# A change to a kernel

A Trainium2 kernel in raw Bass. Each change is traced through the code before it is run; then its result is given, and at the end why.

## The inputs

From the reference program:

~~~python
kernel_name = 'mk_gnn_preln_d2_gnn_r64_0e9eaa'
~~~

The reference program's inputs, by name, type and shape:

~~~text
x: float32 [100000, 128]
src: int32 [50000]
dst: int32 [50000]
edge_attr_4: float32 [50000, 4]
L0_gnn_bases_W: float32 [4, 128, 16]
L0_gnn_comb_W: float32 [128, 128]
L0_gnn_comb_b: float32 [128]
L0_gnn_bias: float32 [128]
L1_gnn_ln1_g: float32 [128]
L1_gnn_ln1_b: float32 [128]
L1_gnn_Wq: float32 [128, 128]
L1_gnn_bq: float32 [128]
L1_gnn_Wk: float32 [128, 128]
L1_gnn_bk: float32 [128]
L1_gnn_Wv: float32 [128, 128]
L1_gnn_bv: float32 [128]
L1_gnn_We: float32 [4, 128]
L1_gnn_Wskip: float32 [128, 128]
L1_gnn_bskip: float32 [128]
L1_gnn_Wbeta: float32 [384, 1]
L1_gnn_ln2_g: float32 [128]
L1_gnn_ln2_b: float32 [128]
L1_gnn_W1: float32 [128, 512]
L1_gnn_b1: float32 [512]
L1_gnn_W2: float32 [512, 128]
L1_gnn_b2: float32 [128]
~~~

## The kernel

This version passes the check below. Parts that the changes do not touch are left out, as marked.

~~~python
from contextlib import ExitStack
import concourse.bass as bass
from concourse import mybir
ALU = mybir.AluOpType
ACT = mybir.ActivationFunctionType
F32 = mybir.dt.float32
F16 = mybir.dt.float16
BF16 = mybir.dt.bfloat16
I32 = mybir.dt.int32
AX_X = mybir.AxisListType.X
P = 128
TILES = 4
GROUP = P * TILES
C = 128
# ... lines 15 to 20 stand in the diff
MIX = BASES * AGGS
AGG_ORDER = (1, 0, 3, 2)
HEADS1 = 4
D1 = C // HEADS1
EDGE_C = 4
# ... lines 26 to 50 stand in the diff
    return ap.rearrange("p a b -> p (a b)")
def spread(ap, n):
    return ap.rearrange("p (a o) -> p a o", o=1).to_broadcast([ap.shape[0], ap.shape[1], n])
def over(ap, n):
    return ap.rearrange("p (o a) -> p o a", o=1).to_broadcast([ap.shape[0], n, ap.shape[1]])
class Scope:
# ... lines 57 to 59 left out
    def sb(self, name, shape, dt=F32):
        return self.ctx.enter_context(self.nc.sbuf_tensor(f"{self.tag}_{name}", list(shape), dt))
    def ps(self, name, shape, dt=F32):
        return self.ctx.enter_context(self.nc.psum_tensor(f"{self.tag}_ps_{name}", list(shape), dt))
    def sem(self, name):
        self.sems.append(self.ctx.enter_context(self.nc.semaphore(f"{self.tag}_{name}")))
        return self.sems[-1]
    def clear(self):
        for sem in self.sems:
# ... lines 69 to 72 left out
def prepare(nc, shape, keep, dram, src, dst):
    N, E, GE, GN = shape
    HB = GN // 2
    with ExitStack() as ctx:
# ... lines 77 to 88 left out
        begin = m.sb("begin", [GE, GROUP])
        zero_row = m.sb("zero_row", [GE, GROUP])
        begin_row = m.sb("begin_row", [1, GE + 1])
        factor = m.sb("factor", [GE, 2, GROUP])
        parts = m.sb("parts", [P, 2, TILES * GE])
# ... lines 94 to 103 left out
        s_id, s_iota, s_ramp, s_chain = m.sem("id"), m.sem("iota"), m.sem("ramp"), m.sem("chain")
        s_last, s_carry, s_runs, s_runroot = m.sem("last"), m.sem("carry"), m.sem("runs"), m.sem("runroot")
        s_same, s_cols, s_turned, s_parts = m.sem("same"), m.sem("cols"), m.sem("turned"), m.sem("parts")
        s_hot, s_hist, s_counts, s_root = m.sem("hot"), m.sem("hist"), m.sem("counts"), m.sem("root")
        s_dinv, s_store, s_node, s_taken = m.sem("dinv"), m.sem("store"), m.sem("node"), m.sem("taken")
# ... lines 109 to 154 left out
        def _(v):
            done = [0]
            def chain(instruction):
                done[0] += 1
                instruction.then_inc(s_chain, 1)
                v.wait_ge(s_chain, done[0])
# ... lines 161 to 221 left out
            v.wait_ge(s_root, 1)
            v.reciprocal(dinv[:, :, :], dinv[:, :, :]).then_inc(s_dinv, 1)
            for j in range(TILES):
# ... lines 225 to 228 left out
                v.tensor_scalar(keep["lonew"][:, j, :], taken, 0.0, float(EPS) ** 0.5, ALU.is_equal, ALU.mult).then_inc(s_taken, 1)
        @block.tensor
        def _(pe):
            ident = keep["ident"]
            pe.wait_ge(s_id, 2)
            pe.wait_ge(s_last, 1)
            pe.transpose(turned[0][0:1, 0:GE], begin[:, GROUP - 1:GROUP], ident[0:GE, 0:GE]).then_inc(s_carry, 1)
            pe.wait_ge(s_last, 2)
            pe.transpose(turned[1][0:GE, 0:1], begin_row[:, 0:GE], ident[0:1, 0:1]).then_inc(s_carry, 1)
# ... lines 238 to 259 left out
class Chain:
    def __init__(self, eng, sem, steps):
        self.eng, self.sem, self.steps = eng, sem, steps
    def start(self, g):
        self.at = g * self.steps
    def __call__(self, instruction):
# ... lines 266 to 279 stand in the diff
                                  op0=ALU.mult, op1=ALU.add)
def index_of(keep, GE, kinds, g):
    a, b = kinds
    return keep["index"][:, a:b, :].rearrange("p k (j g) -> p (k j) g", g=GE)[:, :, bass.ds(g, 1)]
def edges0(nc, shape, keep, dram, x, bases_W, comb_W, comb_b):
    N, E, GE, GN = shape
    with ExitStack() as ctx:
# ... lines 287 to 292 left out
        ones = m.sb("ones", [1, P])
        gidx = m.sb("gidx", [P, 2, 2 * TILES], I32)
        sidx = m.sb("sidx", [P, 2, TILES], I32)
        rows = m.sb("rows", [P, 2, 2 * TILES, C])
        scale = m.sb("scale", [P, 2, TILES])
        same = m.sb("same", [P, 2, GROUP])
        barrier = m.sb("barrier", [P, 2, GROUP])
        stats = m.sb("stats", [P, 2 * TILES, 6])
        tmp = m.sb("tmp", [P, 4, 2 * TILES])
        mean = m.sb("mean", [P, 2, 2 * TILES])
        var = m.sb("var", [P, 2, 2 * TILES])
        root = m.sb("root", [P, 2, 2 * TILES])
        rstd = m.sb("rstd", [P, 2 * TILES])
        normed = m.sb("normed", [P, 2, 2 * TILES, C])
# ... lines 307 to 309 left out
        square = m.sb("square", [BD, 2, GROUP])
        value = m.sb("value", [P, GROUP])
        factor = m.sb("factor", [P, 2, GROUP])
# ... lines 313 to 322 left out
        p_turn = m.ps("turn", [P, 2, GROUP])
# ... lines 324 to 328 left out
        s_weights, s_ready = m.sem("weights"), m.sem("ready")
        s_gidx, s_sidx, s_issue = m.sem("gidx"), m.sem("sidx"), m.sem("issue")
        s_rows = [m.sem(f"rows{i}") for i in range(2)]
# ... lines 332 to 334 left out
        s_moment, s_var, s_root, s_rstd, s_norm = (m.sem(n) for n in ("moment", "var", "root", "rstd", "norm"))
        s_turn, s_hT, s_wide, s_bases, s_scales, s_mix = (m.sem(n) for n in ("turn", "hT", "wide", "bases", "scales", "mix"))
        s_twin, s_top, s_sub, s_exp, s_barrier = (m.sem(n) for n in ("twin", "top", "sub", "exp", "barrier"))
        s_factor = [m.sem(f"factor{i}") for i in range(2)]
        s_scan, s_mean, s_meansq, s_varb, s_std = (m.sem(n) for n in ("scan", "mean", "meansq", "varb", "std"))
        s_aggs, s_sum, s_prod, s_reduced, s_mixsum, s_out = (m.sem(n) for n in ("aggs", "sum", "prod", "reduced", "mixsum", "out"))
        s_go = m.sem("go")
# ... lines 342 to 393 left out
            def roots(g, slot, turn):
                act.wait_ge(s_var, g + 1)
                act.activation(root[:, slot, :], var[:, slot, :], ACT.Sqrt, bias=keep["eps"][:, :]).then_inc(s_root, 1)
# ... lines 397 to 436 left out
            def row_moments(g, slot, turn):
                moment.start(g)
                v.wait_ge(s_rows[slot], 128 * (turn + 1))
                moments(v, moment, rows[:, slot], stats, tmp, mean[:, slot, :], var[:, slot, :]).then_inc(s_var, 1)
            def normalise(g, slot, turn):
                v.wait_ge(s_root, g + 1)
                v.reciprocal(rstd[:, :], root[:, slot, :]).then_inc(s_rstd, 1)
                if after(g, 2):
                    v.wait_ge(s_turn, g - 1)
                v.wait_ge(s_rstd, g + 1)
                for k in range(2 * TILES):
                    last = v.tensor_scalar(normed[:, slot, k, :], rows[:, slot, k, :], mean[:, slot, k:k + 1], rstd[:, k:k + 1],
                                           ALU.subtract, ALU.mult)
                last.then_inc(s_norm, 1)
# ... lines 451 to 490 left out
            def finish(g, slot, turn):
                v.wait_ge(s_sum, 3 * g + 3)
                v.reciprocal(mixsum[:, :], mixsum[:, :]).then_inc(s_mixsum, 1)
                v.wait_ge(s_mixsum, g + 1)
                v.wait_ge(s_reduced, 4 * (g + 1))
                if after(g, 2):
                    v.wait_ge(s_scatter[slot], 64 * turn)
                v.tensor_tensor(outrow[:, slot, :, :].rearrange("p j (h d) -> p (j h) d", h=HEADS0),
                                p_out[:, :, :].rearrange("p j (h d) -> p (j h) d", h=HEADS0), spread(mixsum[:, :], D0),
                                ALU.mult).then_inc(s_out, 1)
# ... lines 501 to 552 left out
def nodes0(nc, shape, keep, dram, x, bases_W, comb_W, comb_b, bias):
    N, E, GE, GN = shape
# ... lines 555 to 563 left out
        ones = m.sb("ones", [1, P])
        rows = m.sb("rows", [P, 2, TILES, C])
        mixed = m.sb("mixed", [P, 2, TILES, C])
        stats = m.sb("stats", [P, TILES, 6])
        tmp = m.sb("tmp", [P, 4, TILES])
        mean = m.sb("mean", [P, 2, TILES])
        var = m.sb("var", [P, 2, TILES])
        root = m.sb("root", [P, 2, TILES])
        rstd = m.sb("rstd", [P, TILES])
        normed = m.sb("normed", [P, 2, TILES, C])
# ... lines 574 to 580 left out
        residual = m.sb("residual", [P, 2, TILES, C])
        part = m.sb("part", [P, TILES, C])
        x1 = m.sb("x1", [P, 2, TILES, C])
        p_turn = m.ps("turn", [P, GROUP])
# ... lines 585 to 587 left out
        s_weights, s_ready = m.sem("weights"), m.sem("ready")
        s_rows = [m.sem(f"rows{i}") for i in range(2)]
        s_mixed = [m.sem(f"mixed{i}") for i in range(2)]
        s_store = [m.sem(f"store{i}") for i in range(2)]
        s_moment, s_var, s_root, s_rstd, s_norm = (m.sem(n) for n in ("moment", "var", "root", "rstd", "norm"))
        s_turn, s_hT, s_mix, s_top, s_sub, s_exp = (m.sem(n) for n in ("turn", "hT", "mix", "top", "sub", "exp"))
        s_sum, s_prod, s_reduced, s_small, s_part, s_x1 = (m.sem(n) for n in ("sum", "prod", "reduced", "small", "part", "x1"))
        s_added, s_residual = m.sem("added"), m.sem("residual")
        s_go = m.sem("go")
# ... lines 597 to 633 left out
            def roots(g, slot, turn):
                act.wait_ge(s_var, g + 1)
                act.activation(root[:, slot, :], var[:, slot, :], ACT.Sqrt, bias=keep["eps"][:, :]).then_inc(s_root, 1)
# ... lines 637 to 657 left out
            def row_moments(g, slot, turn):
                moment.start(g)
                v.wait_ge(s_rows[slot], 16 * (turn + 1))
                moments(v, moment, rows[:, slot], stats, tmp, mean[:, slot, :], var[:, slot, :]).then_inc(s_var, 1)
            def normalise(g, slot, turn):
                v.wait_ge(s_root, g + 1)
                v.reciprocal(rstd[:, :], root[:, slot, :]).then_inc(s_rstd, 1)
                if after(g, 2):
                    v.wait_ge(s_turn, g - 1)
                v.wait_ge(s_rstd, g + 1)
                for k in range(TILES):
                    last = v.tensor_scalar(normed[:, slot, k, :], rows[:, slot, k, :], mean[:, slot, k:k + 1], rstd[:, k:k + 1],
                                           ALU.subtract, ALU.mult)
                last.then_inc(s_norm, 1)
# ... lines 672 to 740 left out
def edges1(nc, shape, keep, dram, edge_attr, ln_g, ln_b, wts, biases, We):
    N, E, GE, GN = shape
    K = 2 * TILES
    names = ("k", "v", "q")
    with ExitStack() as ctx:
# ... lines 746 to 749 left out
        bias = m.sb("bias", [C, 3])
        norm = m.sb("norm", [C, 2])
# ... lines 752 to 755 left out
        rows = m.sb("rows", [P, 2, K, C])
# ... lines 757 to 759 left out
        stats = m.sb("stats", [P, K, 6])
        tmp = m.sb("tmp", [P, 4, K])
        mean = m.sb("mean", [P, 2, K])
        var = m.sb("var", [P, 2, K])
        root = m.sb("root", [P, 2, K])
        rstd = m.sb("rstd", [P, K])
        mean2 = m.sb("mean2", [P, K])
        var2 = m.sb("var2", [P, 2, K])
        square = m.sb("square", [P, K])
        root2 = m.sb("root2", [P, 2, K])
        factor = m.sb("factor", [P, K])
        rectified = m.sb("rectified", [P, K, C])
        normed = m.sb("normed", [P, 2, K, C])
        xT = m.sb("xT", [P, 2, 2, GROUP])
# ... lines 774 to 786 left out
        p_turn = m.ps("turn", [P, 2, GROUP])
# ... lines 788 to 791 left out
        s_weights, s_ready, s_zero = m.sem("weights"), m.sem("ready"), m.sem("zero")
        s_bias, s_const = m.sem("bias"), m.sem("const")
        s_gidx, s_sidx, s_issue = m.sem("gidx"), m.sem("sidx"), m.sem("issue")
        s_rows = [m.sem(f"rows{i}") for i in range(2)]
# ... lines 796 to 798 left out
        s_moment, s_var, s_root, s_rstd = (m.sem(n) for n in ("moment", "var", "root", "rstd"))
        s_moment2, s_var2, s_root2, s_norm = (m.sem(n) for n in ("moment2", "var2", "root2", "norm"))
        s_turn, s_attrT, s_xT, s_k, s_qv, s_vq, s_qk, s_score = (m.sem(n) for n in ("turn", "attrT", "xT", "k", "qv", "vq", "qk", "score"))
# ... lines 802 to 807 left out
        s_go = m.sem("go")
# ... lines 809 to 863 left out
            def roots(g, slot, turn):
                act.wait_ge(s_var, g + 1)
                act.activation(root[:, slot, :], var[:, slot, :], ACT.Sqrt, bias=keep["eps"][:, :]).then_inc(s_root, 1)
            def roots2(g, slot, turn):
                act.wait_ge(s_var2, g + 1)
                act.activation(root2[:, slot, :], var2[:, slot, :], ACT.Sqrt, bias=keep["eps"][:, :]).then_inc(s_root2, 1)
                act.wait_ge(s_same[slot], 16 * (turn + 1))
                if after(g, 2):
                    act.wait_ge(s_fade, 2 * (g - 1))
                act.activation(barrier[:, slot, :], same[:, slot, :], ACT.Copy, scale=HUGE, bias=-HUGE).then_inc(s_barrier, 1)
# ... lines 874 to 894 left out
        def _(v):
# ... lines 896 to 909 left out
            def row_moments(g, slot, turn):
                moment.start(g)
                v.wait_ge(s_rows[slot], 128 * (turn + 1))
                moments(v, moment, rows[:, slot], stats, tmp, mean[:, slot, :], var[:, slot, :]).then_inc(s_var, 1)
# ... lines 914 to 965 left out
            def finish(g, slot, turn):
# ... lines 967 to 973 left out
                v.tensor_tensor(outrow[:, slot, :, :].rearrange("p j (h d) -> p (j h) d", h=HEADS1),
                                p_numer[:, :, :].rearrange("p j (h d) -> p (j h) d", h=HEADS1), spread(inverse[:, :], D1), ALU.mult).then_inc(s_out, 1)
            skewed(v, GE, (row_moments, 0), (running_top, 1), (rectify, 0), (accumulate, 1), (normalise, 0), (finish, 1), (score, 0))
        @block.tensor
        def _(pe):
            ident = keep["ident"]
# ... lines 980 to 982 left out
            last.then_inc(s_ready, 1)
            pe.wait_ge(s_ready, 2)
# ... lines 985 to 997 left out
            def turns(g, slot, turn):
# ... lines 999 to 1004 left out
                pe.transpose(p_score[0:TILES * EDGE_C, 0:P], fold(attr[:, slot, :, :]), ident[:, :]).then_inc(s_attrp, 1)
                pe.wait_ge(s_norm, g + 1)
                if after(g, 1):
                    pe.wait_ge(s_xT, g)
                for k in range(K):
                    last = pe.transpose(p_turn[:, k // TILES, (k % TILES) * P:(k % TILES + 1) * P], normed[:, slot, k, :], ident[:, :])
                last.then_inc(s_turn, 1)
            def project(g, slot, turn):
                pe.wait_ge(s_attrT, g + 1)
                pe.wait_ge(s_xT, g + 1)
# ... lines 1015 to 1017 left out
                for i, bank in enumerate((p_k, p_v)):
                    pe.matmul(bank[:, :], weight[:, i, :], xT[:, slot, 0, :], start=True, stop=False)
                    for j in range(TILES):
                        last = pe.matmul(bank[:, j * P:(j + 1) * P], w_edge[:, j, :], attrT[:, slot, :], start=False, stop=(j == TILES - 1))
                last.then_inc(s_k, 1)
                pe.matmul(p_q[:, :], weight[:, 2, :], xT[:, slot, 1, :], start=True, stop=True).then_inc(s_qv, 1)
# ... lines 1024 to 1096 stand in the diff
                return vec.rearrange("(p o) -> p o", o=1)
            def row(vec):
                return vec.rearrange("(o n) -> o n", o=1)
            for tile, source in (
                (skip_raw[:, :], prm["Wskip"]), (w1_raw[:, :], prm["W1"]),
                (w2[:, :, :], prm["W2"].rearrange("(k p) c -> p k c", p=P)),
                (norm[:, 0:1], column(prm["ln1_g"])), (norm[:, 1:2], column(prm["ln1_b"])),
                (norm[:, 2:3], column(prm["ln2_g"])), (norm[:, 3:4], column(prm["ln2_b"])),
                (skip_row[:, :], row(prm["bskip"])), (b2_row[:, :], row(prm["b2"])),
            ):
                sp.dma_start(tile, source).then_inc(s_weights, 16)
            for k in range(CH):
                sp.dma_start(b1_raw[:, k:k + 1], column(prm["b1"][k * P:(k + 1) * P])).then_inc(s_weights, 16)
# ... lines 1110 to 1183 stand in the diff
            def chain(instruction):
# ... lines 1185 to 1249 stand in the diff
                                                  op0=ALU.mult, op1=ALU.add)
                last.then_inc(s_blend, 1)
                v.wait_ge(s_blend, 2 * g + 2)
# ... lines 1253 to 1341 stand in the diff
    assert N % TILES == 0 and GE % 2 == 0 and GN % 2 == 0 and GE <= P and GN <= 2 * P
    shape = (N, E, GE, GN)
    dram = {name: nc.dram_tensor(name, dims, F32).ap() for name, dims in (
        ("mixed", (GN * GROUP, C)), ("attended", (GN * GROUP, C)), ("x1", (GN * GROUP, C)),
        ("same", (GE, GROUP)), ("factor", (GE, 2, GROUP)), ("dinv", (GN * GROUP, 1)))}
    with ExitStack() as ctx:
        def sb(name, dims, dt=F32):
            return ctx.enter_context(nc.sbuf_tensor(name, dims, dt))
        keep = dict(ident=sb("ident", [P, P]), eps=sb("eps", [P, 1]), one=sb("one", [P, 1]),
# ... lines 1351 to 1359 left out
def kernel(**inputs):
# ... lines 1361 to 1371 left out
    result = run_bass_kernel_spmd(nc, [arrays], core_ids=[0])
    return result.results[0]["out_x"]
~~~

## The check

Each version is built for the chip and then run in the instruction-level simulator with its race detector on. The run must end, and the outputs must be finite and agree with the reference within bounds. A version can fail by a data race, a semaphore race, a deadlock, NaN or inf, wrong values, a read of memory that it has not written, or a refusal by the build. The simulator fills memory that was never written with NaN and refuses most reads of bytes that still belong to an earlier tile.

## Change 1, to the kernel above

~~~diff
--- before.py
+++ after.py
@@ -15,6 +15,7 @@
 EPS = 1e-5
 NOWHERE = 1 << 20
 HUGE = 3.0e38
+INV_E = 0.36787944117144233
 HEADS0, BASES, AGGS = 8, 4, 4
 D0 = C // HEADS0
 BD = BASES * D0
@@ -26,25 +27,24 @@
 HID = 4 * C
 def after(g, n):
     return not isinstance(g, int) or g >= n
-def skewed(eng, count, *stages, peel=0):
+def skewed(eng, count, *stages, peel=0, width=2):
     deepest = max(lag for _, lag in stages)
-    head = 2 * ((deepest + 3) // 2)
-    for t in range(head):
-        for stage, lag in stages:
-            if 0 <= t - lag < count:
-                stage(t - lag, (t - lag) % 2, (t - lag) // 2)
-    pairs = max(0, (count - peel - head) // 2)
-    if pairs:
-        with eng.Fori(0, pairs) as k:
-            for u in range(2):
+    head = width * -(-(deepest + width) // width)
+    steps = max(0, (count - peel - head) // width)
+    def peeled(begin, end):
+        for t in range(begin, end):
+            for stage, lag in stages:
+                if 0 <= t - lag < count:
+                    stage(t - lag, (t - lag) % width, (t - lag) // width)
+    peeled(0, head)
+    if steps:
+        with eng.Fori(0, steps) as k:
+            for u in range(width):
                 for stage, lag in stages:
-                    slot = (u - lag) % 2
-                    turn = k + (head + u - lag - slot) // 2
-                    stage(turn * 2 + slot, slot, turn)
-    for t in range(head + 2 * pairs, count + deepest):
-        for stage, lag in stages:
-            if 0 <= t - lag < count:
-                stage(t - lag, (t - lag) % 2, (t - lag) // 2)
+                    slot = (u - lag) % width
+                    turn = k + (head + u - lag - slot) // width
+                    stage(turn * width + slot, slot, turn)
+    peeled(head + width * steps, count + deepest)
 def row_of(vec):
     return vec.rearrange("(o n) -> o n", o=1).to_broadcast([P, vec.shape[0]])
 def fold(ap):
@@ -266,14 +266,14 @@
         instruction.then_inc(self.sem, 1)
         self.at = self.at + 1
         self.eng.wait_ge(self.sem, self.at)
-def moments(v, chain, rows, stats, tmp, mean, var):
+def moments(v, chain, rows, stats, tmp, mean, var, less=False):
     for k in range(rows.shape[1]):
         last = v.bn_stats(stats[:, k, :], rows[:, k, :])
     chain(last)
     v.tensor_tensor(tmp[:, 0, :], stats[:, :, 1], stats[:, :, 4], ALU.add)
     v.tensor_tensor(tmp[:, 1, :], stats[:, :, 1], stats[:, :, 4], ALU.subtract)
     chain(v.tensor_tensor(tmp[:, 2, :], stats[:, :, 2], stats[:, :, 5], ALU.add))
-    v.tensor_scalar(mean, tmp[:, 0, :], 0.5, None, ALU.mult)
+    v.tensor_scalar(mean, tmp[:, 0, :], -0.5 if less else 0.5, None, ALU.mult)
     chain(v.scalar_tensor_tensor(out=tmp[:, 3, :], in0=tmp[:, 1, :], scalar=0.25, in1=tmp[:, 1, :],
                                  op0=ALU.mult, op1=ALU.mult))
     return v.scalar_tensor_tensor(out=var, in0=tmp[:, 2, :], scalar=1.0 / C, in1=tmp[:, 3, :],
@@ -1024,73 +1024,77 @@
             skewed(pe, GE, (scores, 1), (turn_back, 1), (turns, 0), (project, 0), peel=2)
 def nodes1(nc, shape, keep, dram, prm, out):
     N, E, GE, GN = shape
+    CH = HID // P
     with ExitStack() as ctx:
         m = Scope(nc, ctx, "n1")
         skip_raw = m.sb("skip_raw", [C, C])
-        w_skip = m.sb("w_skip", [C, C])
+        w_skip = m.sb("w_skip", [C, C + 1])
         skip_row = m.sb("skip_row", [1, C])
-        b_skip = m.sb("b_skip", [1, TILES, C])
+        b_skip = m.sb("b_skip", [1, C + 1])
         norm = m.sb("norm", [C, 4])
         beta_rows = m.sb("beta_rows", [P, 3, C])
         beta_out = m.sb("beta_out", [P, C])
         beta_skip = m.sb("beta_skip", [P, C])
         scratch = m.sb("scratch", [P, 2, C])
-        w_gate = m.sb("w_gate", [C, 1])
-        b_gate = m.sb("b_gate", [P, 1])
         w1_raw = m.sb("w1_raw", [C, HID])
         w1 = m.sb("w1", [C, HID])
-        b1_raw = m.sb("b1_raw", [P, HID // P])
-        b1 = m.sb("b1", [P, HID // P])
-        w2 = m.sb("w2", [P, HID // P, C])
+        b1_raw = m.sb("b1_raw", [P, CH])
+        b1 = m.sb("b1", [P, CH])
+        w2 = m.sb("w2", [P, CH, C])
         b2_row = m.sb("b2_row", [1, C])
-        b2 = m.sb("b2", [1, TILES, C])
+        rest = m.sb("rest", [1, 2, C + 1])
+        skip_parts = m.sb("skip_parts", [1, 3, 2, C + 1], BF16)
+        b2_parts = m.sb("b2_parts", [1, 3, TILES, C], BF16)
         ones = m.sb("ones", [1, P])
-        rows = m.sb("rows", [P, 2, TILES, C])
-        attended = m.sb("attended", [P, 2, TILES, C])
-        stats = m.sb("stats", [P, TILES, 6])
-        tmp = m.sb("tmp", [P, 4, TILES])
-        mean, var, root = (m.sb(n, [P, 2, TILES]) for n in ("mean", "var", "root"))
-        rstd = m.sb("rstd", [P, 2, TILES])
-        mean2, square, factor = (m.sb(n, [P, TILES]) for n in ("mean2", "square", "factor"))
-        var2, root2 = (m.sb(n, [P, 2, TILES]) for n in ("var2", "root2"))
+        ones_bf = m.sb("ones_bf", [1, P], BF16)
+        half = m.sb("half", [P, 2 * TILES])
+        base = m.sb("base", [P, TILES])
+        rows = m.sb("rows", [P, 4, TILES, C])
+        attended = m.sb("attended", [P, 4, TILES, C])
+        stats = [m.sb(f"stats{i}", [P, TILES, 6]) for i in range(3)]
+        tmp = [m.sb(f"tmp{i}", [P, 4, TILES]) for i in range(3)]
+        mean, var, var2 = (m.sb(n, [P, 2, TILES]) for n in ("mean", "var", "var2"))
+        lessmean2, lessmean3, var3 = (m.sb(n, [P, 2, TILES]) for n in ("lessmean2", "lessmean3", "var3"))
+        spreads = m.sb("spreads", [P, 2, 2 * TILES])
+        scales = m.sb("scales", [P, 2, 2 * TILES])
+        shift2, shift3, scale3 = (m.sb(n, [P, 2, TILES]) for n in ("shift2", "shift3", "scale3"))
         rectified = m.sb("rectified", [P, 2, TILES, C])
         normed = m.sb("normed", [P, 2, TILES, C])
         xT = m.sb("xT", [P, 2, GROUP])
         weighed = m.sb("weighed", [P, 2, TILES, C])
         h1 = m.sb("h1", [P, 2, TILES, C])
-        logit = m.sb("logit", [P, TILES])
+        logit = m.sb("logit", [P, 2, TILES])
         gate = m.sb("gate", [P, 2, TILES])
         beta = m.sb("beta", [P, TILES])
         differ = m.sb("differ", [P, TILES, C])
         blend = m.sb("blend", [P, TILES, C])
         inner = m.sb("inner", [P, 2, TILES, C])
         residual = m.sb("residual", [P, 2, TILES, C])
-        mean3, var3, root3 = (m.sb(n, [P, 2, TILES]) for n in ("mean3", "var3", "root3"))
-        rstd3 = m.sb("rstd3", [P, TILES])
         normed3 = m.sb("normed3", [P, 2, TILES, C])
         x3T = m.sb("x3T", [P, 2, GROUP])
-        hidden = m.sb("hidden", [P, HID // P, GROUP])
+        hidden = m.sb("hidden", [P, CH, GROUP])
         result = m.sb("result", [P, 2, TILES, C])
         p_turn = m.ps("turn", [P, GROUP])
-        p_skip = m.ps("skip", [P, TILES, C])
-        p_gate = m.ps("gate", [P, GROUP])
+        p_skip = m.ps("skip", [P, 2, GROUP])
         p_turn3 = m.ps("turn3", [P, GROUP])
         p_hid = [m.ps(f"hid{i}", [P, GROUP]) for i in range(2)]
         p_y = [m.ps(f"y{i}", [P, TILES, C]) for i in range(2)]
         s_weights, s_consts, s_prep, s_ready = m.sem("weights"), m.sem("consts"), m.sem("prep"), m.sem("ready")
-        s_rows = [m.sem(f"rows{i}") for i in range(2)]
-        s_att = [m.sem(f"att{i}") for i in range(2)]
+        s_rows = [m.sem(f"rows{i}") for i in range(4)]
+        s_att = [m.sem(f"att{i}") for i in range(4)]
         s_store = [m.sem(f"store{i}") for i in range(2)]
-        s_moment, s_var, s_root, s_rstd = (m.sem(n) for n in ("moment", "var", "root", "rstd"))
-        s_moment2, s_var2, s_root2, s_norm = (m.sem(n) for n in ("moment2", "var2", "root2", "norm"))
+        s_moment, s_moment3, s_var, s_scales, s_shift2, s_norm = (m.sem(n) for n in ("moment", "moment3", "var", "scales", "shift2", "norm"))
         s_turn, s_xT, s_skip, s_weighed, s_h1 = (m.sem(n) for n in ("turn", "xT", "skip", "weighed", "h1"))
-        s_logit, s_gate, s_beta, s_blend, s_inner, s_inner1 = (m.sem(n) for n in ("logit", "gate", "beta", "blend", "inner", "inner1"))
-        s_residual, s_moment3, s_var3, s_root3, s_norm3 = (m.sem(n) for n in ("residual", "moment3", "var3", "root3", "norm3"))
+        s_logit, s_gate, s_beta, s_blend, s_inner = (m.sem(n) for n in ("logit", "gate", "beta", "blend", "inner"))
+        s_residual, s_var3, s_scale3, s_shift3, s_norm3 = (m.sem(n) for n in ("residual", "var3", "scale3", "shift3", "norm3"))
         s_turn3, s_x3T, s_up, s_hidden, s_down, s_result = (m.sem(n) for n in ("turn3", "x3T", "up", "hidden", "down", "result"))
-        s_factor, s_rstd3, s_chain = m.sem("factor"), m.sem("rstd3"), m.sem("chain")
-        CH = HID // P
+        s_chain = m.sem("chain")
         s_go = m.sem("go")
         block = m.block()
+        def skip_tiles(part):
+            return p_skip[:, :, 0:2 * (C + 1)].rearrange("p b (k c) -> p b k c", k=2)[:, :, :, part]
+        def by_bank(tiles):
+            return tiles.rearrange("p (b k) c -> p b k c", b=2)
         @block.sync
         def _(sp):
             def column(vec):
@@ -1110,74 +1114,109 @@
             for k in range(3):
                 sp.dma_start(beta_rows[:, k, :], row_of(prm["Wbeta"][k * C:(k + 1) * C, :].rearrange("n o -> (n o)"))).then_inc(s_weights, 16)
             def load(g, slot, turn):
-                if after(g, 2):
-                    sp.wait_ge(s_moment2, 5 * (g - 1))
-                    sp.sem_inc(s_go, 1)
-                    sp.wait_ge(s_residual, g - 1)
+                if after(g, 4):
+                    sp.wait_ge(s_residual, g - 3)
                     sp.sem_inc(s_go, 1)
                 sp.dma_start(rows[:, slot, :, :], node_rows(dram["x1"], GN * GROUP, g)[0]).then_inc(s_rows[slot], 16)
-                if after(g, 2):
-                    sp.wait_ge(s_blend, 2 * (g - 1))
-                    sp.wait_ge(s_weighed, g - 1)
+                if after(g, 4):
+                    sp.wait_ge(s_blend, 2 * (g - 3))
+                    sp.wait_ge(s_weighed, g - 3)
                     sp.sem_inc(s_go, 1)
                 sp.dma_start(attended[:, slot, :, :], node_rows(dram["attended"], GN * GROUP, g)[0]).then_inc(s_att[slot], 16)
             def store(g, slot, turn):
                 sp.wait_ge(s_result, g + 1)
                 sp.sem_inc(s_go, 1)
                 target, n = node_rows(out, N, g)
-                sp.dma_start(target, result[0:n, slot, :, :]).then_inc(s_store[slot], 16)
-            skewed(sp, GN, (load, 0), (store, 3), peel=2)
+                sp.dma_start(target, result[0:n, slot % 2, :, :]).then_inc(s_store[slot % 2], 16)
+            skewed(sp, GN, (load, 0), (store, 5), peel=2, width=4)
             for i in range(2):
                 sp.wait_ge(s_store[i], 16 * (GN // 2))
         @block.gpsimd
         def _(pool):
+            pool.memset(half[:, :], -0.5)
+            pool.memset(base[:, :], INV_E).then_inc(s_consts, 1)
             pool.wait_ge(s_ready, 1)
+            def scale(g, slot, turn):
+                slot %= 2
+                pool.wait_ge(s_var, g + 1)
+                if after(g, 2):
+                    pool.wait_ge(s_norm, g - 1)
+                pool.tensor_tensor(scales[:, slot, :], spreads[:, slot, :], half[:, :], ALU.pow).then_inc(s_scales, 1)
+                pool.wait_ge(s_scales, g + 1)
+                pool.tensor_tensor(shift2[:, slot, :], lessmean2[:, slot, :], scales[:, slot, TILES:2 * TILES], ALU.mult).then_inc(s_shift2, 1)
+            def gates(g, slot, turn):
+                slot %= 2
+                pool.wait_ge(s_logit, 2 * g + 2)
+                pool.tensor_tensor(gate[:, slot, :], base[:, :], logit[:, slot, :], ALU.pow).then_inc(s_gate, 1)
             def weigh(g, slot, turn):
                 pool.wait_ge(s_att[slot], 16 * (turn + 1))
                 if after(g, 2):
                     pool.wait_ge(s_logit, 2 * (g - 1))
-                pool.tensor_tensor(weighed[:, slot, :, :], attended[:, slot, :, :], over(beta_out[:, :], TILES), ALU.mult).then_inc(s_weighed, 1)
-                pool.wait_ge(s_moment2, 5 * g + 1)
+                pool.tensor_tensor(weighed[:, slot % 2, :, :], attended[:, slot, :, :], over(beta_out[:, :], TILES), ALU.mult).then_inc(s_weighed, 1)
+            def first_norm(g, slot, turn):
+                slot %= 2
                 if after(g, 2):
                     pool.wait_ge(s_inner, g - 1)
-                pool.tensor_tensor(h1[:, slot, :, :], rectified[:, slot, :, :], spread(rstd[:, slot, :], C), ALU.mult).then_inc(s_h1, 1)
+                pool.tensor_tensor(h1[:, slot, :, :], rectified[:, slot, :, :], spread(scales[:, slot, 0:TILES], C), ALU.mult).then_inc(s_h1, 1)
+            def scale_inner(g, slot, turn):
+                slot %= 2
+                pool.wait_ge(s_var3, g + 1)
+                if after(g, 2):
+                    pool.wait_ge(s_norm3, g - 1)
+                pool.tensor_tensor(scale3[:, slot, :], var3[:, slot, :], half[:, 0:TILES], ALU.pow).then_inc(s_scale3, 1)
+                pool.wait_ge(s_scale3, g + 1)
+                pool.tensor_tensor(shift3[:, slot, :], lessmean3[:, slot, :], scale3[:, slot, :], ALU.mult).then_inc(s_shift3, 1)
             def add(g, slot, turn):
                 pool.wait_ge(s_inner, g + 1)
                 if after(g, 2):
                     pool.wait_ge(s_result, g - 1)
-                pool.tensor_tensor(residual[:, slot, :, :], rows[:, slot, :, :], inner[:, slot, :, :], ALU.add).then_inc(s_residual, 1)
-            skewed(pool, GN, (weigh, 0), (add, 1))
+                pool.tensor_tensor(residual[:, slot % 2, :, :], rows[:, slot, :, :], inner[:, slot % 2, :, :], ALU.add).then_inc(s_residual, 1)
+            skewed(pool, GN, (scale, 0), (gates, 1), (first_norm, 0), (weigh, 0), (scale_inner, 1), (add, 1), width=4)
         @block.scalar
         def _(act):
-            def roots(g, slot, turn):
-                act.wait_ge(s_var, g + 1)
-                act.activation(root[:, slot, :], var[:, slot, :], ACT.Sqrt, bias=keep["eps"][:, :]).then_inc(s_root, 1)
-            def roots2(g, slot, turn):
-                act.wait_ge(s_var2, g + 1)
-                act.activation(root2[:, slot, :], var2[:, slot, :], ACT.Sqrt, bias=keep["eps"][:, :]).then_inc(s_root2, 1)
-            def gates(g, slot, turn):
-                act.wait_ge(s_logit, 2 * g + 2)
-                act.activation(gate[:, slot, :], logit[:, :], ACT.Exp, scale=-1.0).then_inc(s_gate, 1)
+            def normalise3(g, slot, turn):
+                slot %= 2
+                act.wait_ge(s_shift3, g + 1)
+                if after(g, 2):
+                    act.wait_ge(s_turn3, g - 1)
+                for k in range(TILES):
+                    last = act.activation(normed3[:, slot, k, :], inner[:, slot, k, :], ACT.Identity,
+                                          scale=scale3[:, slot, k:k + 1], bias=shift3[:, slot, k:k + 1])
+                last.then_inc(s_norm3, 1)
+            def columns3(g, slot, turn):
+                if after(g, 2):
+                    act.wait_ge(s_up, CH * (g - 1))
+                act.wait_ge(s_turn3, g + 1)
+                act.activation(x3T[:, slot % 2, :], p_turn3[:, :], ACT.Copy).then_inc(s_x3T, 1)
+            def relu(g, k):
+                if after(g, 1):
+                    act.wait_ge(s_down, CH * (g - 1) + k + 1)
+                act.wait_ge(s_up, CH * g + k + 1)
+                act.activation(hidden[:, k, :], p_hid[k % 2][:, :], ACT.Relu, bias=b1[:, k:k + 1]).then_inc(s_hidden, 1)
+            def relus_first(g, slot, turn):
+                relu(g, 0)
+                relu(g, 1)
+            def normalise(g, slot, turn):
+                slot %= 2
+                act.wait_ge(s_shift2, g + 1)
+                if after(g, 2):
+                    act.wait_ge(s_turn, g - 1)
+                for k in range(TILES):
+                    last = act.activation(normed[:, slot, k, :], rectified[:, slot, k, :], ACT.Identity,
+                                          scale=scales[:, slot, TILES + k:TILES + k + 1], bias=shift2[:, slot, k:k + 1])
+                last.then_inc(s_norm, 1)
+            def relu_third(g, slot, turn):
+                relu(g, 2)
             def columns(g, slot, turn):
                 if after(g, 2):
                     act.wait_ge(s_skip, g - 1)
                 act.wait_ge(s_turn, g + 1)
-                act.activation(xT[:, slot, :], p_turn[:, :], ACT.Copy).then_inc(s_xT, 1)
-            def roots3(g, slot, turn):
-                act.wait_ge(s_var3, g + 1)
-                act.activation(root3[:, slot, :], var3[:, slot, :], ACT.Sqrt, bias=keep["eps"][:, :]).then_inc(s_root3, 1)
-            def mlp(g, slot, turn):
-                if after(g, 2):
-                    act.wait_ge(s_up, CH * (g - 1))
-                act.wait_ge(s_turn3, g + 1)
-                act.activation(x3T[:, slot, :], p_turn3[:, :], ACT.Copy).then_inc(s_x3T, 1)
-                for k in range(CH):
-                    if after(g, 1):
-                        act.wait_ge(s_down, CH * (g - 1) + k + 1)
-                    act.wait_ge(s_up, CH * g + k + 1)
-                    act.activation(hidden[:, k, :], p_hid[k % 2][:, :], ACT.Relu, bias=b1[:, k:k + 1]).then_inc(s_hidden, 1)
+                act.activation(xT[:, slot % 2, :], p_turn[:, :], ACT.Copy).then_inc(s_xT, 1)
+            def relu_last(g, slot, turn):
+                relu(g, 3)
             act.wait_ge(s_ready, 1)
-            skewed(act, GN, (roots, 0), (gates, 1), (roots2, 0), (roots3, 1), (columns, 0), (mlp, 1))
+            skewed(act, GN, (normalise3, 2), (columns3, 2), (relus_first, 2), (normalise, 0), (relu_third, 2), (columns, 0),
+                   (relu_last, 2), width=4)
         @block.vector
         def _(v):
             done = [0]
@@ -1185,65 +1224,71 @@
                 done[0] += 1
                 instruction.then_inc(s_chain, 1)
                 v.wait_ge(s_chain, done[0])
-            v.memset(ones[:, :], 1.0).then_inc(s_consts, 1)
+            def parts(target, source, remain):
+                chain(v.tensor_copy(remain, source))
+                for i in range(3):
+                    chain(v.tensor_copy(target[i], remain))
+                    chain(v.tensor_tensor(remain, remain, target[i], ALU.subtract))
+            v.memset(ones[:, :], 1.0)
+            v.memset(ones_bf[:, :], 1.0).then_inc(s_consts, 1)
             v.wait_ge(s_weights, 16 * (9 + CH + 3))
             v.tensor_scalar(w1[:, :], w1_raw[:, :], norm[:, 2:3], None, ALU.mult)
             v.tensor_tensor(beta_out[:, :], beta_rows[:, 0, :], beta_rows[:, 2, :], ALU.add)
             v.tensor_tensor(beta_skip[:, :], beta_rows[:, 1, :], beta_rows[:, 2, :], ALU.subtract)
-            chain(v.tensor_scalar(w_skip[:, :], skip_raw[:, :], norm[:, 0:1], None, ALU.mult))
+            chain(v.tensor_scalar(w_skip[:, 0:C], skip_raw[:, :], norm[:, 0:1], None, ALU.mult))
             v.wait_ge(s_prep, 1)
-            v.tensor_tensor(b1[:, :], b1_raw[:, :], p_gate[:, 0:CH], ALU.add)
-            for j in range(TILES):
-                v.tensor_copy(b2[:, j, :], b2_row[:, :])
-                last = v.tensor_tensor(b_skip[:, j, :], skip_row[:, :], p_turn[0:1, 0:C], ALU.add)
-            last.then_inc(s_consts, 1)
-            v.tensor_tensor(scratch[:, 0, :], w_skip[:, :], beta_skip[:, :], ALU.mult)
-            v.wait_ge(s_prep, 2)
-            chain(v.tensor_tensor(scratch[:, 1, :], p_skip[:, 0, :], beta_skip[:, :], ALU.mult))
-            v.tensor_reduce(w_gate[:, :], scratch[:, 0, :], AX_X, ALU.add)
-            v.tensor_reduce(b_gate[:, :], scratch[:, 1, :], AX_X, ALU.add).then_inc(s_ready, 1)
-            moment, moment2, moment3 = Chain(v, s_moment, 3), Chain(v, s_moment2, 5), Chain(v, s_moment3, 3)
-            def row_moments(g, slot, turn):
+            v.tensor_tensor(b1[:, :], b1_raw[:, :], p_hid[0][:, 0:CH], ALU.add)
+            chain(v.tensor_tensor(b_skip[:, 0:C], skip_row[:, :], p_turn[0:1, 0:C], ALU.add))
+            v.tensor_tensor(scratch[:, 0, :], w_skip[:, 0:C], beta_skip[:, :], ALU.mult)
+            chain(v.tensor_tensor(scratch[0:1, 1, :], b_skip[:, 0:C], beta_skip[0:1, :], ALU.mult))
+            v.tensor_reduce(w_skip[:, C:C + 1], scratch[:, 0, :], AX_X, ALU.add)
+            chain(v.tensor_reduce(b_skip[:, C:C + 1], scratch[0:1, 1, :], AX_X, ALU.add))
+            parts([skip_parts[:, i, 0, :] for i in range(3)], b_skip[:, :], rest[:, 0, :])
+            parts([b2_parts[:, i, 0, :] for i in range(3)], b2_row[:, :], rest[:, 1, 0:C])
+            for i in range(3):
+                v.tensor_copy(skip_parts[:, i, 1, :], skip_parts[:, i, 0, :])
+                for j in range(1, TILES):
+                    last = v.tensor_copy(b2_parts[:, i, j, :], b2_parts[:, i, 0, :])
+            last.then_inc(s_ready, 1)
+            moment, moment3 = Chain(v, s_moment, 8), Chain(v, s_moment3, 4)
+            def first_norms(g, slot, turn):
                 moment.start(g)
                 v.wait_ge(s_rows[slot], 16 * (turn + 1))
-                moments(v, moment, rows[:, slot], stats, tmp, mean[:, slot, :], var[:, slot, :]).then_inc(s_var, 1)
-            def rectify(g, slot, turn):
-                v.wait_ge(s_root, g + 1)
-                if after(g, 2):
+                two = slot % 2
+                if after(g, 2):
+                    v.wait_ge(s_norm, g - 1)
                     v.wait_ge(s_h1, g - 1)
-                v.reciprocal(rstd[:, slot, :], root[:, slot, :]).then_inc(s_rstd, 1)
-                v.wait_ge(s_rstd, 3 * g + 1)
-                moment2.start(g)
+                moments(v, moment, rows[:, slot], stats[0], tmp[0], mean[:, two, :], var[:, two, :])
                 for k in range(TILES):
-                    last = v.tensor_scalar(rectified[:, slot, k, :], rows[:, slot, k, :], mean[:, slot, k:k + 1], 0.0, ALU.subtract, ALU.max)
-                moment2(last)
-                moment2(moments(v, moment2, rectified[:, slot], stats, tmp, mean2[:, :], square[:, :]))
-                v.tensor_tensor(square[:, :], square[:, :], rstd[:, slot, :], ALU.mult).then_inc(s_rstd, 1)
-                v.wait_ge(s_rstd, 3 * g + 2)
-                v.tensor_tensor(var2[:, slot, :], square[:, :], rstd[:, slot, :], ALU.mult).then_inc(s_var2, 1)
-            def normalise(g, slot, turn):
-                v.wait_ge(s_root2, g + 1)
-                v.reciprocal(factor[:, :], root2[:, slot, :]).then_inc(s_rstd, 1)
-                v.wait_ge(s_rstd, 3 * g + 3)
-                v.tensor_tensor(factor[:, :], factor[:, :], rstd[:, slot, :], ALU.mult).then_inc(s_factor, 1)
-                if after(g, 2):
-                    v.wait_ge(s_turn, g - 1)
-                v.wait_ge(s_factor, g + 1)
-                for k in range(TILES):
-                    last = v.tensor_scalar(normed[:, slot, k, :], rectified[:, slot, k, :], mean2[:, k:k + 1], factor[:, k:k + 1], ALU.subtract, ALU.mult)
-                last.then_inc(s_norm, 1)
+                    last = v.tensor_scalar(rectified[:, two, k, :], rows[:, slot, k, :], mean[:, two, k:k + 1], 0.0, ALU.subtract, ALU.max)
+                moment(last)
+                v.tensor_scalar(spreads[:, two, 0:TILES], var[:, two, :], EPS, None, ALU.add)
+                moment(moments(v, moment, rectified[:, two], stats[1], tmp[1], lessmean2[:, two, :], var2[:, two, :], less=True))
+                v.scalar_tensor_tensor(out=spreads[:, two, TILES:2 * TILES], in0=spreads[:, two, 0:TILES], scalar=EPS, in1=var2[:, two, :],
+                                       op0=ALU.mult, op1=ALU.add).then_inc(s_var, 1)
             def logits(g, slot, turn):
+                two = slot % 2
                 v.wait_ge(s_weighed, g + 1)
-                v.tensor_reduce(logit[:, :], weighed[:, slot, :, :], AX_X, ALU.add).then_inc(s_logit, 1)
+                v.tensor_reduce(logit[:, two, :], weighed[:, two, :, :], AX_X, ALU.add).then_inc(s_logit, 1)
                 v.wait_ge(s_logit, 2 * g + 1)
                 v.wait_ge(s_skip, g + 1)
-                v.scalar_tensor_tensor(out=logit[:, :], in0=p_gate[:, 0:TILES], scalar=b_gate[:, 0:1], in1=logit[:, :],
-                                       op0=ALU.add, op1=ALU.add).then_inc(s_logit, 1)
-                v.tensor_tensor(differ[:, :, :], p_skip[:, :, :], attended[:, slot, :, :], ALU.subtract).then_inc(s_blend, 1)
+                v.tensor_tensor(logit[:, two, :].rearrange("p (b k) -> p b k", b=2), skip_tiles(C),
+                                logit[:, two, :].rearrange("p (b k) -> p b k", b=2), ALU.add).then_inc(s_logit, 1)
+                v.tensor_tensor(by_bank(differ[:, :, :]), skip_tiles(slice(0, C)), by_bank(attended[:, slot, :, :]), ALU.subtract).then_inc(s_blend, 1)
+            def finish(g, slot, turn):
+                slot %= 2
+                v.wait_ge(s_down, CH * (g + 1))
+                v.wait_ge(s_residual, g + 1)
+                if after(g, 2):
+                    v.wait_ge(s_store[slot], 8 * (g - slot))
+                v.tensor_tensor(result[:, slot, :, :], p_y[slot][:, :, :], residual[:, slot, :, :], ALU.add).then_inc(s_result, 1)
             def blends(g, slot, turn):
+                two = slot % 2
                 v.wait_ge(s_gate, g + 1)
-                chain3(v.tensor_scalar(beta[:, :], gate[:, slot, :], 1.0, None, ALU.add), g, 1)
-                chain3(v.reciprocal(beta[:, :], beta[:, :]), g, 2)
+                v.tensor_scalar(beta[:, :], gate[:, two, :], 1.0, None, ALU.add).then_inc(s_beta, 1)
+                v.wait_ge(s_beta, 2 * g + 1)
+                v.reciprocal(beta[:, :], beta[:, :]).then_inc(s_beta, 1)
+                v.wait_ge(s_beta, 2 * g + 2)
                 v.wait_ge(s_blend, 2 * g + 1)
                 for k in range(TILES):
                     last = v.scalar_tensor_tensor(out=blend[:, k, :], in0=differ[:, k, :], scalar=beta[:, k:k + 1], in1=attended[:, slot, k, :],
@@ -1253,89 +1298,74 @@
                 v.wait_ge(s_h1, g + 1)
                 if after(g, 2):
                     v.wait_ge(s_residual, g - 1)
-                v.tensor_tensor(inner[:, slot, :, :], blend[:, :, :], h1[:, slot, :, :], ALU.add).then_inc(s_inner, 1)
-            def chain3(instruction, g, step):
-                instruction.then_inc(s_beta, 1)
-                v.wait_ge(s_beta, 2 * g + step)
-            def inner_moments(g, slot, turn):
+                    v.wait_ge(s_norm3, g - 1)
+                v.tensor_tensor(inner[:, two, :, :], blend[:, :, :], h1[:, two, :, :], ALU.add).then_inc(s_inner, 1)
                 moment3.start(g)
                 v.wait_ge(s_inner, g + 1)
-                moments(v, moment3, inner[:, slot], stats, tmp, mean3[:, slot, :], var3[:, slot, :]).then_inc(s_var3, 1)
-            def normalise3(g, slot, turn):
-                v.wait_ge(s_root3, g + 1)
-                v.reciprocal(rstd3[:, :], root3[:, slot, :]).then_inc(s_rstd3, 1)
-                if after(g, 2):
-                    v.wait_ge(s_turn3, g - 1)
-                v.wait_ge(s_rstd3, g + 1)
-                for k in range(TILES):
-                    last = v.tensor_scalar(normed3[:, slot, k, :], inner[:, slot, k, :], mean3[:, slot, k:k + 1], rstd3[:, k:k + 1], ALU.subtract, ALU.mult)
-                last.then_inc(s_norm3, 1)
-            def finish(g, slot, turn):
-                v.wait_ge(s_down, CH * (g + 1))
-                v.wait_ge(s_residual, g + 1)
-                if after(g, 2):
-                    v.wait_ge(s_store[slot], 16 * turn)
-                v.tensor_tensor(result[:, slot, :, :], p_y[slot][:, :, :], residual[:, slot, :, :], ALU.add).then_inc(s_result, 1)
-            skewed(v, GN, (row_moments, 0), (logits, 1), (rectify, 0), (blends, 1), (normalise, 0), (inner_moments, 1),
-                   (finish, 2), (normalise3, 1))
+                moment3(moments(v, moment3, inner[:, two], stats[2], tmp[2], lessmean3[:, two, :], var3[:, two, :], less=True))
+                v.tensor_scalar(var3[:, two, :], var3[:, two, :], EPS, None, ALU.add).then_inc(s_var3, 1)
+            skewed(v, GN, (first_norms, 0), (logits, 1), (finish, 3), (blends, 1), width=4)
         @block.tensor
         def _(pe):
             ident = keep["ident"]
             pe.wait_ge(s_weights, 16 * (9 + CH + 3))
             pe.matmul(p_turn[0:1, 0:C], norm[:, 1:2], skip_raw[:, :], start=True, stop=True)
             for k in range(CH):
-                last = pe.matmul(p_gate[:, k:k + 1], w1_raw[:, k * P:(k + 1) * P], norm[:, 3:4], start=True, stop=True)
+                last = pe.matmul(p_hid[0][:, k:k + 1], w1_raw[:, k * P:(k + 1) * P], norm[:, 3:4], start=True, stop=True)
             last.then_inc(s_prep, 1)
             pe.wait_ge(s_consts, 2)
-            pe.matmul(p_skip[:, 0, :], ones[:, :], b_skip[:, 0, :], start=True, stop=True).then_inc(s_prep, 1)
             pe.wait_ge(s_ready, 1)
+            def turns3(g, slot, turn):
+                pe.wait_ge(s_norm3, g + 1)
+                if after(g, 1):
+                    pe.wait_ge(s_x3T, g)
+                for k in range(TILES):
+                    last = pe.transpose(p_turn3[:, k * P:(k + 1) * P], normed3[:, slot % 2, k, :], ident[:, :])
+                last.then_inc(s_turn3, 1)
+            def up(g, slot, k):
+                if after(g, 1) or k >= 2:
+                    pe.wait_ge(s_hidden, CH * g + k - 1)
+                pe.matmul(p_hid[k % 2][:, :], w1[:, k * P:(k + 1) * P], x3T[:, slot % 2, :], start=True, stop=True).then_inc(s_up, 1)
+            def down(g, slot, k):
+                pe.wait_ge(s_hidden, CH * g + k + 1)
+                for j in range(TILES):
+                    last = pe.matmul(p_y[slot % 2][:, j, :], hidden[:, k, j * P:(j + 1) * P], w2[:, k, :], start=False, stop=(k == CH - 1 and j == TILES - 1))
+                last.then_inc(s_down, 1)
+            def mlp_first(g, slot, turn):
+                if after(g, 2):
+                    pe.wait_ge(s_result, g - 1)
+                for i in range(3):
+                    pe.matmul(fold(p_y[slot % 2][:, :, :]), ones_bf[:, :], fold(b2_parts[:, i, :, :]), start=(i == 0), stop=False)
+                pe.wait_ge(s_x3T, g + 1)
+                up(g, slot, 0)
+                up(g, slot, 1)
+                down(g, slot, 0)
+                up(g, slot, 2)
+                down(g, slot, 1)
             def turns(g, slot, turn):
                 pe.wait_ge(s_norm, g + 1)
                 if after(g, 1):
                     pe.wait_ge(s_xT, g)
                 for k in range(TILES):
-                    last = pe.transpose(p_turn[:, k * P:(k + 1) * P], normed[:, slot, k, :], ident[:, :])
+                    last = pe.transpose(p_turn[:, k * P:(k + 1) * P], normed[:, slot % 2, k, :], ident[:, :])
                 last.then_inc(s_turn, 1)
+            def mlp_last(g, slot, turn):
+                up(g, slot, 3)
+                down(g, slot, 2)
+                down(g, slot, 3)
             def skips(g, slot, turn):
-                pe.wait_ge(s_xT, g + 1)
                 if after(g, 1):
                     pe.wait_ge(s_blend, 2 * g - 1)
                     pe.wait_ge(s_logit, 2 * g)
-                pe.matmul(fold(p_skip[:, :, :]), ones[:, :], fold(b_skip[:, :, :]), start=True, stop=False)
+                for b in range(2):
+                    for i in range(3):
+                        pe.matmul(p_skip[:, b, 0:2 * (C + 1)], ones_bf[:, :], fold(skip_parts[:, i, :, :]), start=(i == 0), stop=False)
+                pe.wait_ge(s_xT, g + 1)
                 for j in range(TILES):
-                    pe.matmul(p_skip[:, j, :], xT[:, slot, j * P:(j + 1) * P], w_skip[:, :], start=False, stop=(j == TILES - 1))
-                    last = pe.matmul(p_gate[:, j:j + 1], xT[:, slot, j * P:(j + 1) * P], w_gate[:, :], start=True, stop=True)
+                    last = pe.matmul(p_skip[:, j // 2, (j % 2) * (C + 1):(j % 2 + 1) * (C + 1)], xT[:, slot % 2, j * P:(j + 1) * P], w_skip[:, :],
+                                     start=False, stop=(j % 2 == 1))
                 last.then_inc(s_skip, 1)
-            def mlp(g, slot, turn):
-                pe.wait_ge(s_norm3, g + 1)
-                if after(g, 1):
-                    pe.wait_ge(s_x3T, g)
-                for k in range(TILES):
-                    last = pe.transpose(p_turn3[:, k * P:(k + 1) * P], normed3[:, slot, k, :], ident[:, :])
-                last.then_inc(s_turn3, 1)
-                pe.wait_ge(s_x3T, g + 1)
-                if after(g, 2):
-                    pe.wait_ge(s_result, g - 1)
-                y = p_y[slot]
-                pe.matmul(fold(y[:, :, :]), ones[:, :], fold(b2[:, :, :]), start=True, stop=False)
-                def up(k):
-                    if after(g, 1) or k >= 2:
-                        pe.wait_ge(s_hidden, CH * g + k - 1)
-                    pe.matmul(p_hid[k % 2][:, :], w1[:, k * P:(k + 1) * P], x3T[:, slot, :], start=True, stop=True).then_inc(s_up, 1)
-                def down(k):
-                    pe.wait_ge(s_hidden, CH * g + k + 1)
-                    for j in range(TILES):
-                        last = pe.matmul(y[:, j, :], hidden[:, k, j * P:(j + 1) * P], w2[:, k, :], start=False, stop=(k == CH - 1 and j == TILES - 1))
-                    last.then_inc(s_down, 1)
-                up(0)
-                up(1)
-                down(0)
-                up(2)
-                down(1)
-                up(3)
-                down(2)
-                down(3)
-            skewed(pe, GN, (turns, 0), (skips, 0), (mlp, 1))
+            skewed(pe, GN, (turns3, 2), (mlp_first, 2), (turns, 0), (mlp_last, 2), (skips, 0), width=4)
 def build(nc, a, out):
     N, E = a["x"].shape[0], a["src"].shape[0]
     GE, GN = -(-E // GROUP), -(-N // GROUP)
~~~

### Trace

1. Hunks in order.
 - `INV_E`; `skewed` gains `width`, `steps`, `peeled`.
 - `moments` gains `less`, which negates the stored mean.
 - `nodes1` buffers: `w_skip` grows to 129 columns, `b_skip` becomes [1, 129], bf16 `skip_parts`/`b2_parts`, `half`, `base`, four-slot `rows`/`attended`, three `stats`/`tmp`; PSUM `p_skip` [P,2,512], `p_gate` gone.
 - SP: load waits of distance 4, store at lag 5.
 - Pool: two memsets, `scale`, `gates`, `first_norm`, `weigh`, `scale_inner`, `add`.
 - Act: normalisations by Identity, `relu` split; Sqrt and Exp gone.
 - Vector: preamble without the wait `s_prep >= 2`, 8-step and 4-step chains.
 - PE: mlp split at lag 2, bf16 bias matmuls, skip matmuls of 129 columns.

2. Does `skewed` keep its width-2 behaviour for the other functions? Deepest 0, 1, 2, 3 give heads 2, 4, 4, 6, equal to `2 * ((deepest + 3) // 2)`. Width 4 gives SP ceil(9/4)*4 = 12, vector 8, pool, act and PE 8. The first loop g is head-lag: 7 for SP store, 5 for `finish`, 6 for mlp. Each is at least 4, so `after` returning True on a register expression is right. At u=0, lag=3: slot 1, turn = k + (8-3-1)/4 = k+1, g = 4k+5. The remainder starts at `head + width * steps`. Closed.

3. PSUM: turn 1, skip 2, turn3 1, hid 2, y 2, which is 8 banks. Each skip output is 258 columns in one bank; the second tile starts at column 129, byte 516, a multiple of 4. The bf16 bias with `start=(i == 0)` covers all 258 columns before the fp32 matmuls accumulate. `skip_tiles(slice(0, C))` has three free dims, strides 512, 129, 1. The Trainium skill's page on DVE scalar operands gives `s3s3d3_tt` three 3-D patterns, and the SBUF page takes partitions apart from the step pairs, so it fits. Only one input comes from PSUM.

4. Arithmetic. Second half of `spreads` is (var+eps)*eps + var2. The old factor was rstd/sqrt(var2*rstd^2+eps), equal to 1/sqrt(var2+eps*(var+eps)). `less=True` yields -mean, so shift is -mean*scale and Identity gives (x-mean)*scale. `base ** logit` is exp(-logit). Column C of `w_skip` and `b_skip` holds the products with `beta_skip`, summed. Smallest base is about 1e-10, power finite. Values agree.

5. Chains. `first_norms`: 3 inside `moments`, 1 for rectify, 3 again, 1 outer: 8 = `Chain(v, s_moment, 8)`. Inner: 3+1 = 4. Is `var` complete before `spreads` reads it? Its instruction carries no increment, but the later rectify's increment is awaited and the vector queue is strict FIFO. Closed by `moment(last)`.

6. Slot reuse. `load(4)` overwrites `rows[0]` after `s_residual >= 1`; add(0) waited `s_inner`, issued after all vector reads of rows(0). `attended[0]` waits blend 2 and weighed 1, covering all three readers. `rectified`, `lessmean2`, `spreads` at g=2: `s_norm >= 1`, `s_h1 >= 1`. `scales` at g=2 is rewritten after `s_var >= 3`, which follows that h1 wait. `inner` at g=2: residual 1, norm3 1. `logit[0]` at g=2: blends(0) had awaited gate 1. `finish` at g=5: `8 * (5 - 1)` = 32 = two stores on slot 1, g=1 and g=3. Closed.

7. Cycles? Middle trip t=10. Vector: first_norms(10), logits(9), finish(7), blends(9). finish(7) needs store(5), which SP issues at its t=10 after load(10), which needs residual(6) and blend(6), made at trip 7. It needs down of 7, from PE trip 9. PE trip 9: turns3(7), mlp_first(7), turns(9), mlp_last(7), skips(9); Act trip 9: normalise3(7), columns3, relus 0-1, normalise(9), relu 2, columns(9), relu 3. up 2 needs hidden 0; turns(9) needs norm(9), before relu 2; down 3 needs relu 3, after columns(9), whose turn(9) is already issued. Pool scale_inner(9) waits for blends(9), which needs gates(9) and h1(9), both earlier on Pool. The last trips drain in the same order. No cycle.

8. Prologue. PE's prep matmuls into `p_hid[0]` and `p_turn` are read by vector after `s_prep >= 1`, and PE waits `s_ready` before reuse. The bf16 parts are each chained; the replicas end in `last.then_inc(s_ready, 1)`. `s_consts >= 2` needs one increment from Pool and one from vector, so both must have arrived.

9. Who orders Pool's own constants before Pool reads them? Writers: `pool.memset(half[:, :], -0.5)`, no increment, then `pool.memset(base[:, :], INV_E).then_inc(s_consts, 1)`. Only PE waits on `s_consts`. First reader, scale(0): `pool.tensor_tensor(scales[:, slot, :], spreads[:, slot, :], half[:, :], ALU.pow)`. Pool's waits before it are `s_ready >= 1` and `s_var >= 1`, with `after(0, 2)` false.
 - `s_ready` comes from vector, which had waited on `s_weights` (DMA), `s_chain` (itself) and `s_prep >= 1`.
 - PE gives `s_prep` 1 before `pe.wait_ge(s_consts, 2)`, having waited only on `s_weights`. The old second `s_prep` increment after the consts wait, and vector's wait for it, are removed.
 - `s_var` 1 follows `s_rows[0] >= 16` and vector chains; load(0) waits for nothing.
 No path carries completion of the `half` memset to the read.

10. Does Pool's program order close it? The Trainium skill's GPSIMD page says that consecutive Pool instructions do not synchronise the cores: completion gates only what waits on the semaphore. Each core here reads only partitions it wrote itself, so its stale-byte case is not exactly this one, and silicon would likely read -0.5. That is no semaphore order, though. The kernel orders a dependence of exactly this shape explicitly, with `pool.wait_ge(s_scales, g + 1)` between pow and mult on the same partitions, and vector chains do likewise. The `half` read stays unordered for a detector that needs a completion wait.

11. `base`: gates(0) waits `s_logit >= 2`, vector waited `s_skip >= 1`, and PE waited `s_consts >= 2` before it. That one is ordered, and later `half` reads follow scale(0)'s wait on `s_scales`. Only the earliest read of `half`, in scale(0), is exposed.

12. Ranking: arithmetic, counts, banks and cycles closed. One fault stands: Pool's write of `half` against its read in scale(0), with no completion wait between them on any schedule. The uncertainty is whether the detector takes Pool's order as enough. A data race is the forecast.

Verdict before the run: it fails with a data race (chance of passing: 40 in 100).

### Result

The version failed with a data race.

~~~text
RaceCondition: Single-core race (core 0)
READ(n1_half) without proper synchronization with prior op WRITE(n1_half) which is Pool instruction #3538, but this READ is only synchronized with Pool instructions through #3537.
Prior Instruction I-5073 :  PL Memset out=[dt.float32@n1_half_set:[[8, 128], [1, 8]]] mode=Const constant=3204448256 
Current Instruction I-5077 :  PL TensorTensor wait:S[n1_var]>=1 out=[dt.float32@n1_scales_set:[[16, 128], [1, 8]]] in=[dt.float32@n1_spreads_set:[[16, 128], [1, 8]], dt.float32@n1_half_set:[[8, 128], [1, 8]]] op=AluOpType.pow  update:S[n1_scales]++1
~~~

## Trying a fix

Step 9 found it. Pool write #3538, I-5073, is the `half` memset of -0.5; I-5077 is the pow in scale(0), synchronized only through #3537. A completion wait on Pool must come before it; placed after both memsets, it covers `base` as well.

~~~diff
--- before.py
+++ after.py
@@ -1136,4 +1136,5 @@
             pool.memset(half[:, :], -0.5)
             pool.memset(base[:, :], INV_E).then_inc(s_consts, 1)
+            pool.wait_ge(s_consts, 2)
             pool.wait_ge(s_ready, 1)
             def scale(g, slot, turn):
~~~

`s_consts` receives one increment from Pool and one from vector, so a count of 2 needs the `base` memset complete, and `half` precedes it in Pool's queue. Vector increments before any wait of its own in this block, so the new wait closes no cycle, and PE's count stays 2. The open risk is a second fault hidden behind this early stop, in the reordered slots or the pow values; the counts recounted from the printed lines hold. Chance of passing: 85 in 100.

The patched version passed the check.

The pass confirms that the added wait orders `half` before scale(0); the patched version was not run on a chip. The patch cures the fault with a real completion wait. Count 2 also waits for vector's memsets, but vector raises `s_consts` before `s_ready`, which Pool awaits next, so that part holds Pool back no further. No part of the change is given up.

## Why change 1 failed

The rule, borne out by the failing run and the pass, is that the checker wants a completion wait or an explicit drain between a write and a read of the same bytes even when both are Pool instructions; program order on Pool is not enough. Before the change Pool had no constants of its own here: its first operation read `attended` and `beta_out`, ordered by `s_att` and `s_ready`.

On a chip harm is unlikely. Both operands cover 128 partitions, so each Q7 core reads what it wrote, and the stale-byte case on the Trainium skill's GPSIMD page needs a different core; not run.

The trace in hindsight. Step 9 decided it: it follows `s_ready` and `s_var` back without meeting `s_consts`, and the message prints the pair that it names. The result settles step 10's doubt: the detector does not take Pool's program order as enough. Step 11 also holds: `gates(0)` inherits the order through `s_logit`, `s_skip` and PE's `s_consts` wait. The patched version's pass showed no second fault behind this one. Step 10's "silicon would likely read -0.5" is a judgement that was not run.

To carry over. When a change makes a Pool instruction read what an earlier Pool instruction wrote, such as a memset of a constant, look for a wait on Pool that carries that write's completion, or an explicit drain. Trace every semaphore Pool waits on back to its increments, because a wait placed only on PE orders Pool only if PE's later increments reach it before the read.
